# A change to a kernel

A Trainium2 kernel in Tile. Each change is traced through the code before it is run; then its result is given, and at the end why.

## The inputs

From the reference program:

~~~python
kernel_name = 'mk_cond_seq_d2_seqx_r2_9f001e'
~~~

The reference program's inputs, by name, type and shape:

~~~text
x: float32 [8, 512, 512]
cond_1024: float32 [8, 512]
mask_BxSxSx11_ik0: int32 [8, 512, 512, 11]
L0_cond_W_self: float32 [512, 1024]
L0_cond_b_self: float32 [512]
L0_cond_w_bias: float32 [11]
L0_cond_b_bias: float32 []
L0_cond_Wq: float32 [2, 512, 512]
L0_cond_bq: float32 [2, 512]
L0_cond_Wk: float32 [2, 512, 512]
L0_cond_bk: float32 [2, 512]
L0_cond_Wout: float32 [2, 16, 32, 512]
L0_cond_bout: float32 [2, 512]
L1_cond_ln_g: float32 [512]
L1_cond_ln_b: float32 [512]
L1_cond_Wg: float32 [512, 512]
L1_cond_bg: float32 [512]
L1_cond_Wb: float32 [512, 512]
L1_cond_bb: float32 [512]
L1_cond_Wqkv: float32 [1536, 512]
L1_cond_bqkv: float32 [1536]
L1_cond_Wp: float32 [512, 512]
L1_cond_bp: float32 [512]
L1_cond_W1: float32 [2048, 512]
L1_cond_b1: float32 [2048]
L1_cond_W2: float32 [512, 2048]
L1_cond_b2: float32 [512]
~~~

## The kernel

This version passes the check below. Parts that the changes do not touch are left out, as marked.

~~~python
import math
from contextlib import ExitStack
import concourse.bass as bass
import concourse.tile as tile
from concourse import mybir
from concourse.masks import make_identity
from concourse._compat import with_exitstack
F32 = mybir.dt.float32
BF16 = mybir.dt.bfloat16
I32 = mybir.dt.int32
AF = mybir.ActivationFunctionType
ALU = mybir.AluOpType
AX = mybir.AxisListType
PSUM = bass.MemoryType.PSUM
DRAM = bass.MemoryType.DRAM
B, N, F = 8, 512, 512
P = 128
C = N // P
H = 16
DH = F // H
HG = H // 4
NG = 20
D2 = 2 * NG
HM = H * D2
KB = HM // P
L = 11
BH = B // 2
MH = BH * NG
BIG = 9000000000000000.0
EPS = 1e-05
COLS = ["bk0", "bk1", "bq0", "bq1", "bg", "bb", "ln_g", "ln_b", "b_q", "b_k", "b_v"]
ROW_BP, ROW_BOUT, ROW_SELF = 0, 1, 3
@with_exitstack
def graph_then_self_attention(ctx: ExitStack, tc: tile.TileContext, x, cond_t, adj, w_self_t, wq, wk_t,
                              wout_t, wg_t, wb_t, wqkv_t, wp_t, cols, rows, edge, out):
    nc = tc.nc
    def blocks(ap):
        return ap.rearrange("(c p) f -> p c f", p=P)
    const = ctx.enter_context(tc.tile_pool(name="const", bufs=1))
    dram = ctx.enter_context(tc.tile_pool(name="dram", bufs=1, space=DRAM))
    ident = const.tile([P, P], F32, name="ident")
    make_identity(nc, ident)
    vec = const.tile([P, len(COLS), C], F32, name="vec")
    col = {name: vec[:, i, :] for i, name in enumerate(COLS)}
    edge_bc = const.tile([P, L + 1], F32, name="edge_bc")
    minus_half = const.tile([P, C], F32, name="minus_half")
    nc.vector.memset(minus_half, -0.5)
    gates_t = const.tile([P, 2, C, B], F32, name="gates_t")
    gates = dram.tile([B, 2, F], F32, name="gates")
    mid = dram.tile([B, N, F], F32, name="mid")
    c_d = dram.tile([B, 6, F], BF16, name="c_d")
    q_d = dram.tile([B, 3, HM], BF16, name="q_d")
    vo_d = dram.tile([B, 2, NG, F], F32, name="vo_d")
    with ExitStack() as l0:
        w0 = l0.enter_context(tc.tile_pool(name="w0", bufs=1))
        xp = l0.enter_context(tc.tile_pool(name="xp", bufs=3))
        two = l0.enter_context(tc.tile_pool(name="two", bufs=2))
        three = l0.enter_context(tc.tile_pool(name="three", bufs=3))
        pro = l0.enter_context(tc.tile_pool(name="pro", bufs=1))
        wring = l0.enter_context(tc.tile_pool(name="wring", bufs=4))
        ps = l0.enter_context(tc.tile_pool(name="ps0", bufs=4, space=PSUM))
        ps_p = l0.enter_context(tc.tile_pool(name="ps_p", bufs=2, space=PSUM))
        l0.enter_context(tc.manual_schedule())
        def bank(name):
            return ps.tile([P, 512], F32, tag="bank", name=name)
        def pair(name):
            return ps_p.tile([P, 2, 512], F32, tag="pair", name=name)
        def weight(name, src):
# ... lines 69 to 95 stand in the diff
            at = c * P + i * (P // 2)
            for b in range(BH):
                (nc.gpsimd if half == 0 else nc.sync).dma_start(a1[NG * b:NG * (b + 1)], adj[BH * half + b, 0:NG, at:at + P // 2, :])
# ... lines 99 to 132 stand in the diff
            for i in range(2):
                nc.tensor.transpose(pt[:, i * P:i * P + MH], both[:, i, :], ident[:MH, :MH])
            for i, dst in enumerate((mask1, add1)):
                nc.scalar.copy(dst[:, BH * half:BH * (half + 1), c, :],
                               pt[:, i * P:i * P + MH].rearrange("p (b m) -> p b m", b=BH))
        def three_terms(src, terms, rest):
            left = src
            for i in range(3):
                nc.vector.tensor_copy(terms[:, i], left)
# ... lines 142 to 158 stand in the diff
            nc.vector.tensor_reduce(sums[:parts], src, AX.X, ALU.add)
            lt = two.tile([P, n, 6], F32, tag=f"lt{n}", name=f"lt_{name}")
            nc.gpsimd.memset(lt, 1.0)
            nc.vector.tensor_scalar(lt[:parts, :, 0:3], sums[:parts].to_broadcast([parts, n, 3]), 0.0, None, ALU.not_equal)
            LT[name] = lt
        def live_rows(parts, n, dst, name):
            lt = LT[name]
            pl = bank(f"pl_{name}")
# ... lines 167 to 180 stand in the diff
                VT[b] = two.tile([P, C, N], F32, tag="vt", bufs=1, name=f"vt_{b}")
            pv = bank(f"pv_{b}_{f}")
# ... lines 183 to 230 stand in the diff
                for g in (2 * g2, 2 * g2 + 1):
# ... lines 232 to 297 stand in the diff
                r, end = h * D2, (h + 1) * D2
                while r < end:
                    i = r // P
                    to = min(end, (i + 1) * P)
                    at = DH * h - 96 * i
                    nc.sync.dma_start(vo[r - i * P:to - i * P, b % 2, i, at:at + DH],
# ... lines 304 to 316 stand in the diff
            m0, s0 = (t[:, 2 * i:2 * i + 2].rearrange("p c m -> p (c m)") for t in A0[b])
            edges(A0[b, i].rearrange("p c (m l) -> p (c m) l", l=L), P, 2 * NG, m0, s0, "e0")
        def outgoing(b):
            m0, s0 = A0[b]
            MASK[b] = two.tile([P, C, 2, NG], F32, tag="mask", name=f"mask_{b}")
            ADD[b] = two.tile([P, C, 2, NG], F32, tag="add", name=f"add_{b}")
            for d, (m, s) in enumerate(((m0, s0), (mask1[:, b], add1[:, b]))):
                nc.gpsimd.tensor_copy(MASK[b][:, :, d, :], m)
                far = two.tile([P, C, NG], F32, tag="far", bufs=1, name=f"far_{b}_{d}")
                nc.gpsimd.tensor_scalar(far, m, 1.0, BIG, ALU.subtract, ALU.mult)
                nc.gpsimd.tensor_tensor(ADD[b][:, :, d, :], s, far, ALU.add)
        T, WT = {}, {}
        def scores0(b, c):
            cut = slice(c * P, (c + 1) * P)
            pss = pair(f"pss_{b}_{c}")
            for i in range(2):
                on = slice(i * HM // 2, (i + 1) * HM // 2)
                o = pss[:, i, :HM // 2]
                for k in range(C):
                    nc.tensor.matmul(o, SF[b][:, k, cut], KQ[b][:, k, on], start=(k == 0), stop=False)
                nc.tensor.matmul(o, ones_b, QR[b][:, on], start=False, stop=True)
            t = three.tile([P, H, D2], F32, tag="t", name=f"t_{b}_{c}")
            nh = H // 2
            for i in range(2):
                nc.vector.tensor_tensor(t[:, i * nh:(i + 1) * nh], pss[:, i, :HM // 2].rearrange("p (h e) -> p h e", h=nh),
                                        MASK[b][:, c, None].rearrange("p o d m -> p o (d m)").to_broadcast([P, nh, D2]), ALU.mult)
            nc.gpsimd.tensor_tensor(t, t, ADD[b][:, c, None].rearrange("p o d m -> p o (d m)").to_broadcast([P, H, D2]), ALU.add)
            T[b, c] = t
        def exps0(b, c):
            t = T[b, c]
            tv = t.rearrange("p h (d m) -> p (h d) m", d=2)
            top = three.tile([P, 2 * H, 1], F32, tag="top", name=f"top_{b}_{c}")
            nc.vector.tensor_reduce(top, tv, AX.X, ALU.max)
            nc.gpsimd.tensor_tensor(tv, tv, top.to_broadcast([P, 2 * H, NG]), ALU.subtract)
            nc.scalar.activation(tv, tv, AF.Exp)
        def normalize0(b, c):
            tv = T[b, c].rearrange("p h (d m) -> p (h d) m", d=2)
            den = three.tile([P, 2 * H, 1], F32, tag="den", name=f"den_{b}_{c}")
            nc.vector.tensor_reduce(den, tv, AX.X, ALU.add)
            nc.vector.reciprocal(den, den)
            nc.gpsimd.tensor_tensor(tv, tv, den.to_broadcast([P, 2 * H, NG]), ALU.mult)
        def turn_weights(b, c):
            flat = T[b, c].rearrange("p h e -> p (h e)")
            pt = pair(f"ptw_{b}_{c}").rearrange("p a n -> p (a n)")
            for i in range(KB):
                nc.tensor.transpose(pt[:, i * P:(i + 1) * P], flat[:, i * P:(i + 1) * P], ident)
            wt = two.tile([P, KB, P], F32, tag="wt", name=f"wt_{b}_{c}")
            nc.scalar.copy(wt, pt[:, :KB * P].rearrange("p (i n) -> p i n", i=KB))
            WT[b, c] = wt
        def result0(b, c):
            cut = slice(c * P, (c + 1) * P)
            po = bank(f"po_{b}_{c}")
            for g in range(HG):
                nc.tensor.matmul(po[:, g * P:(g + 1) * P], SF[b][:, g, cut], ident, is_transpose=True, start=(g == 0), stop=False)
            for i in range(KB):
                nc.tensor.matmul(po[:, 96 * i:96 * i + P], WT[b, c][:, i, :], vo[:, b % 2, i, :], start=False, stop=(i == KB - 1))
            nc.vector.scalar_tensor_tensor(X[b][:, c, :], po, 0.0, X[b][:, c, :], ALU.max, ALU.add)
            nc.scalar.dma_start(mid[b, c * P:(c + 1) * P, :], X[b][:, c, :])
        def gate_vectors():
            pg = bank("pg")
            for i, (src, name) in enumerate(((wg_t, "wg"), (wb_t, "wb"))):
                w = weight(name, src)
                for f in range(C):
                    at = (i * C + f) * B
                    for k in range(C):
                        nc.tensor.matmul(pg[:, at:at + B], w[:, k, f * P:(f + 1) * P], cond_sb[:, k, :],
                                         start=(k == 0), stop=(k == C - 1))
            gb = pro.tile([P, 2, C, B], F32, name="gb")
            for i, name in enumerate(("bg", "bb")):
                nc.vector.tensor_tensor(gb[:, i], pg[:, i * C * B:(i + 1) * C * B].rearrange("p (c b) -> p c b", b=B),
                                        col[name].unsqueeze(2).to_broadcast([P, C, B]), ALU.add)
            for i, name in enumerate(("ln_g", "ln_b")):
                nc.vector.tensor_tensor(gates_t[:, i], gb[:, 0], col[name].unsqueeze(2).to_broadcast([P, C, B]), ALU.mult)
            nc.vector.tensor_tensor(gates_t[:, 1], gates_t[:, 1], gb[:, 1], ALU.add)
            for i in range(2):
                pr = bank(f"pr_{i}")
                for f in range(C):
                    nc.tensor.transpose(pr[:B, f * P:(f + 1) * P], gates_t[:, i, f, :], ident)
# ... lines 395 to 428 stand in the diff
                normalize0(*slots[n + 1])
# ... lines 430 to 437 stand in the diff
                    exps0(*slots[n + 2])
            if c == 2 and b + 2 < B:
                live_of(b + 2)
# ... lines 441 to 446 stand in the diff
                if b + 1 < B:
                    outgoing(b + 1)
                    load_vo(b + 1)
                if b + 2 < B:
# ... lines 451 to 469 stand in the diff
    zp = ctx.enter_context(tc.tile_pool(name="zp", bufs=1, reuse_waits="tile"))
    hp = ctx.enter_context(tc.tile_pool(name="hp", bufs=2, reuse_waits="tile"))
    qkp = ctx.enter_context(tc.tile_pool(name="qkp", bufs=1, reuse_waits="tile"))
    vp = ctx.enter_context(tc.tile_pool(name="vp", bufs=2, reuse_waits="tile"))
    aop = ctx.enter_context(tc.tile_pool(name="aop", bufs=6, reuse_waits="tile"))
    gp = ctx.enter_context(tc.tile_pool(name="gp", bufs=1, reuse_waits="tile"))
    op = ctx.enter_context(tc.tile_pool(name="op", bufs=2, reuse_waits="tile"))
    ep = ctx.enter_context(tc.tile_pool(name="ep", bufs=8, reuse_waits="tile"))
    tp = ctx.enter_context(tc.tile_pool(name="tp", bufs=8, reuse_waits="tile"))
    small = ctx.enter_context(tc.tile_pool(name="small", bufs=4, reuse_waits="tile"))
    ps_s = ctx.enter_context(tc.tile_pool(name="ps_s1", bufs=2, space=PSUM))
    ps_g = ctx.enter_context(tc.tile_pool(name="ps_g1", bufs=3, space=PSUM))
    ps_a = ctx.enter_context(tc.tile_pool(name="ps_a1", bufs=1, space=PSUM))
    def bank(name):
        return ps_g.tile([P, 512], F32, tag="bank", name=name)
    wqkv = [w1.tile([P, C, F], F32, tag=f"wqkv{i}", name=f"wqkv{i}") for i in range(3)]
    for i in range(3):
        nc.sync.dma_start(wqkv[i], blocks(wqkv_t[i]))
    wp = w1.tile([P, C, F], F32, name="wp")
    nc.sync.dma_start(wp, blocks(wp_t))
    bp_bc = w1.tile([P, F], F32, name="bp_bc")
    nc.sync.dma_start(bp_bc, rows[ROW_BP].partition_broadcast(P))
    X, Z, HT, Q, K, V, AO, GATE, STATS = {}, {}, {}, {}, {}, {}, {}, {}, {}
    def statistics(src, name):
        st = small.tile([P, 6], F32, tag="st", name=f"st_{name}")
        nc.vector.bn_stats(st, src)
        mv = small.tile([P, 2], F32, tag="mv", name=f"mv_{name}")
        nc.vector.bn_aggr(mv, st)
        nc.vector.tensor_scalar(mv[:, 1:2], mv[:, 1:2], EPS, None, ALU.add)
        nc.gpsimd.tensor_tensor(mv[:, 1:2], mv[:, 1:2], minus_half[:, 0:1], ALU.pow)
        STATS[name] = mv
    def value_bias():
        bv = zp.tile([P, C, P], F32, tag="z", name="bv")
        nc.vector.tensor_scalar(bv, col["b_v"].unsqueeze(2).to_broadcast([P, C, P]), att_scale, None, ALU.mult)
        pb = bank("pbv")
        for k in range(C):
            nc.tensor.matmul(pb, bv[:, k, :], wp[:, k, :], start=(k == 0), stop=(k == C - 1))
        nc.vector.tensor_tensor(bp_bc, pb, bp_bc, ALU.add)
    def fetch(b):
        X[b] = xq.tile([P, C, F], F32, tag="xq", name=f"xq_{b}")
        nc.sync.dma_start(X[b], blocks(mid[b]))
    def norm_stats(b, c):
        statistics(X[b][:, c, :], f"{b}_{c}")
    def norm(b, c):
        if c == 0:
            Z[b] = zp.tile([P, C, F], F32, tag="z", name=f"z_{b}")
        mv = STATS[f"{b}_{c}"]
        nc.vector.tensor_scalar(Z[b][:, c, :], X[b][:, c, :], mv[:, 0:1], mv[:, 1:2], ALU.subtract, ALU.mult)
        nc.gpsimd.tensor_tensor(X[b][:, c, :], X[b][:, c, :], bp_bc, ALU.add)
    def turn(b, f):
        if f == 0:
            HT[b] = hp.tile([P, C, N], F32, tag="ht", name=f"ht_{b}")
        pz = bank(f"pz_{b}_{f}")
        for c in range(C):
            nc.tensor.transpose(pz[:, c * P:(c + 1) * P], Z[b][:, c, f * P:(f + 1) * P], ident)
        nc.scalar.activation(HT[b][:, f, :], pz, AF.Identity, bias=gates_t[:, 1, f, b:b + 1], scale=gates_t[:, 0, f, b:b + 1])
    class Group:
        def __init__(self, name, stationary, moving, after):
            self.name, self.stationary, self.moving, self.after = name, stationary, moving, after
        def half(self, n):
            if n == 0:
                self.out = bank(self.name)
# ... lines 532 to 535 left out
    def q_or_k(b, i, f):
        def after(out):
            dst = qkp.tile([P, N], F32, tag=f"{'qk'[i]}{(HG * b + f) % 5}", name=f"{'qk'[i]}_{b}_{f}")
# ... lines 539 to 565 left out
    def scores(n):
        b, g, c = steps[n]
        S[n] = [ps_s.tile([P, 2, N], F32, tag="s", name=f"s_{n}_{pair}") for pair in range(2)]
        for j in range(4):
            on = slice(DH * j, DH * (j + 1))
            nc.tensor.matmul(S[n][j // 2][:, j % 2, :], Q[b, g][on, c * P:(c + 1) * P], K[b, g][on, :], start=True, stop=True)
    def tops(n):
        TOP[n] = small.tile([P, 4], F32, tag="top", name=f"top_{n}")
        DEN[n] = small.tile([P, 4], F32, tag="den", name=f"den_{n}")
        for pair in range(2):
            nc.vector.tensor_reduce(TOP[n][:, 2 * pair:2 * pair + 2], S[n][pair], AX.X, ALU.max, negate=True)
    def exps(n):
        E[n] = []
        for j in range(4):
            e = ep.tile([P, N], F32, tag="e", name=f"e_{n}_{j}")
            nc.scalar.activation(e, S[n][j // 2][:, j % 2, :], AF.Exp, bias=TOP[n][:, j:j + 1], accum_out=DEN[n][:, j:j + 1])
            E[n].append(e)
    def normalize(n, pair):
        at = slice(2 * pair, 2 * pair + 2)
        nc.vector.reciprocal(DEN[n][:, at], DEN[n][:, at])
        for j in (2 * pair, 2 * pair + 1):
            nc.gpsimd.tensor_scalar(E[n][j], E[n][j], DEN[n][:, j:j + 1], att_scale, ALU.mult, ALU.mult)
    def turn_probs(n, j):
        pt = bank(f"pt1_{n}_{j}")
        for k in range(C):
            nc.tensor.transpose(pt[:, k * P:(k + 1) * P], E[n][j][:, k * P:(k + 1) * P], ident)
        et = ET[n, j] = tp.tile([P, C, P], F32, tag="et", name=f"et_{n}_{j}")
        (nc.scalar.copy if j < 2 else nc.vector.tensor_copy)(et, pt.rearrange("p (k n) -> p k n", k=C))
    def weigh(n):
        b, g, c = steps[n]
        if c == 0:
            PAO[b, g] = ps_a.tile([P, 512], F32, tag="pao", name=f"pao_{b}_{g}")
        for k in range(C):
            for j in range(4):
                h = 4 * g + j
                nc.tensor.matmul(PAO[b, g][DH * j:DH * (j + 1), c * P:(c + 1) * P], V[b][:, k, DH * h:DH * (h + 1)],
                                 ET[n, j][:, k, :], start=(k == 0), stop=(k == C - 1))
        if c == C - 1:
            AO[b, g] = aop.tile([P, N], F32, tag="ao", name=f"ao_{b}_{g}")
            nc.scalar.copy(AO[b, g], PAO[b, g])
    def group_of(b, at):
        own = {0: (0, 1), 1: (1, 1), 3: (0, 2), 5: (1, 2), 7: (0, 3), 9: (1, 3)}
        if at in own:
            return q_or_k(b, *own[at])
        if at < 9:
            return project(b - 1, at // 2 - 1) if b > 0 else None
        if b + 1 == B:
            return None
        return q_or_k(b + 1, at - 10, 0) if at < 12 else value(b + 1, at - 12)
    with tc.manual_schedule():
        for b in range(3):
            fetch(b)
        value_bias()
        for c in range(C):
            norm_stats(0, c)
        for c in range(C):
            norm(0, c)
        for f in range(C):
            turn(0, f)
        for group in [q_or_k(0, 0, 0), q_or_k(0, 1, 0)] + [value(0, c) for c in range(C)]:
            group.half(0)
            group.half(1)
        scores(0)
        tops(0)
        exps(0)
        for pair in range(2):
            normalize(0, pair)
        for n, (b, g, c) in enumerate(steps):
# ... lines 634 to 646 stand in the diff
                group.half(0)
            if more:
                normalize(n + 1, 0)
            for j in (2, 3):
                turn_probs(n, j)
            if more:
                normalize(n + 1, 1)
            if b > 0 and at in (3, 5, 7, 9):
                finish(b - 1, (at - 3) // 2)
            if group:
                group.half(1)
            if b == 0 and at < 5 or 11 <= at < 16 and b + 2 < B:
                ahead, i = (1, at) if at < 5 else (b + 2, at - 11)
                if i > 0:
                    norm(ahead, i - 1)
                if i < C:
                    norm_stats(ahead, i)
            if 6 <= at < 10 and b + 1 < B:
                turn(b + 1, at - 6)
            if at == 9 and b > 0 and b + 2 < B:
                fetch(b + 2)
        weigh(len(steps) - 1)
        for c in range(C):
            group = project(B - 1, c)
            group.half(0)
            group.half(1)
        for c in range(C):
            finish(B - 1, c)
def kernel(**inputs):
    import numpy as np
    import concourse.bacc as bacc
    from concourse.bass_utils import run_bass_kernel_spmd
# ... lines 679 to 681 left out
    bqkv = a["L1_cond_bqkv"].reshape(F, 3)
# ... lines 683 to 687 left out
    for d in range(2):
        vectors[f"bk{d}"] = a["L0_cond_bk"][d]
        vectors[f"bq{d}"] = a["L0_cond_bq"][d]
    arrays = {
        "x": a["x"],
        "cond_t": a["cond_1024"].T,
        "adj": a["mask_BxSxSx11_ik0"],
        "w_self_t": a["L0_cond_W_self"].T,
        "wq": a["L0_cond_Wq"],
        "wk_t": a["L0_cond_Wk"].transpose(0, 2, 1),
        "wout_t": a["L0_cond_Wout"].reshape(2, F, F).transpose(0, 2, 1),
        "wg_t": a["L1_cond_Wg"].T,
        "wb_t": a["L1_cond_Wb"].T,
        "wqkv_t": a["L1_cond_Wqkv"].reshape(F, 3, F).transpose(1, 2, 0),
        "wp_t": a["L1_cond_Wp"].T,
        "cols": np.concatenate([columns(vectors[name]) for name in COLS], axis=1),
        "rows": np.concatenate([a["L1_cond_bp"][None], a["L0_cond_bout"], a["L0_cond_b_self"][None]], axis=0),
        "edge": np.concatenate([a["L0_cond_w_bias"], a["L0_cond_b_bias"].reshape(1)]),
# ... lines 706 to 712 left out
    args.append(nc.dram_tensor("out", (B, N, F), F32, kind="ExternalOutput").ap())
# ... lines 714 to 717 left out
~~~

## The check

Each version is built for the chip and then run in the instruction-level simulator with its race detector on. The run must end, and the outputs must be finite and agree with the reference within bounds. A version can fail by a data race, a semaphore race, a deadlock, NaN or inf, wrong values, a read of memory that it has not written, or a refusal by the build. The simulator fills memory that was never written with NaN and refuses most reads of bytes that still belong to an earlier tile. Tile gives a tile its slot at its first write; tiles of one tag take their slots in the order in which the code first writes them, while other ready work may be reordered; a deadlock over slots is found when the kernel is built. The race detector takes semaphore waits and drains, with what follows from them, as order. Queue order serves between TensorE's matmuls and transposes, except in the row-tile case below; on another engine it does not order a compute instruction's write after an earlier compute instruction's read, whatever the distance. It also counts as data races, when nothing orders them, two engines on one PSUM bank and 32-partition quadrant, reads included; two matmuls from different row tiles of one tiling mode into one bank and quadrant; and two Pool instructions in which different Q7 cores both read or both write the same 16 partitions, the cores being counted from each operand's start partition. A wait on an engine's compute instruction covers its earlier compute instructions. Most reads of SBUF or PSUM bytes last written under another tensor's name are refused, padding included.

## Change 1, to the kernel above

~~~diff
--- before.py
+++ after.py
@@ -69,27 +69,28 @@
             t = wring.tile([P, C, F], F32, tag="w", name=name)
             nc.sync.dma_start(t, blocks(src))
             return t
-        cond_sb = pro.tile([P, C, B], F32, name="cond_sb")
-        nc.sync.dma_start(cond_sb, blocks(cond_t))
         x_kv = wring.tile([MH, 2, F], F32, tag="w", name="x_kv")
-        for i in range(2):
+        for i, queue in enumerate((nc.scalar, nc.sync)):
             for b in range(BH):
-                nc.sync.dma_start(x_kv[NG * b:NG * (b + 1), i, :], x[BH * i + b, 0:NG, :])
-        wc = weight("wc", w_self_t[F:2 * F, :])
+                queue.dma_start(x_kv[NG * b:NG * (b + 1), i, :], x[BH * i + b, 0:NG, :])
         ws = w0.tile([P, C, F], F32, name="ws")
         nc.sync.dma_start(ws, blocks(w_self_t[0:F, :]))
-        nc.sync.dma_start(vec, cols.rearrange("p (k c) -> p k c", c=C))
-        nc.sync.dma_start(edge_bc, edge.partition_broadcast(P))
-        def room(name):
-            return w0.tile([P, 3 * C * HM], F32, tag="kq3", name=name)
-        early = room("early")
+        cond_sb = pro.tile([P, C, B], F32, name="cond_sb")
+        nc.scalar.dma_start(cond_sb, blocks(cond_t))
+        wc = wring.tile([P, C, F], F32, tag="w", name="wc")
+        nc.scalar.dma_start(wc, blocks(w_self_t[F:2 * F, :]))
+        early = two.tile([P, C * N], F32, tag="sf", name="early")
         cw = early[:B + 1, 0:F]
-        nc.sync.dma_start(cw[B:B + 1, :], rows[ROW_SELF:ROW_SELF + 1, :])
+        nc.scalar.dma_start(cw[B:B + 1, :], rows[ROW_SELF:ROW_SELF + 1, :])
         X = {}
         def load_x(b):
             X[b] = xp.tile([P, C, F], F32, tag="x", name=f"x_{b}")
             nc.sync.dma_start(X[b], blocks(x[b]))
         load_x(0)
+        nc.sync.dma_start(vec, cols.rearrange("p (k c) -> p k c", c=C))
+        nc.sync.dma_start(edge_bc, edge.partition_broadcast(P))
+        def room(name):
+            return w0.tile([P, 3 * C * HM], F32, tag="kq3", name=name)
         A1, WK = {}, {}
         def load_a1(half, c, i):
             a1 = pro.tile([MH, P // 2, L], I32, tag="a1", bufs=4, name=f"a1_{half}_{c}_{i}")
@@ -99,34 +100,37 @@
             A1[half, c, i] = a1
         for d in range(2):
             WK[d] = weight(f"wk{d}", wk_t[d])
-        for n in range(C):
-            load_a1(0, n // 2, n % 2)
-        ones = const.tile([1, P], F32, name="ones")
-        nc.vector.memset(ones, 1.0)
-        ones_b = const.tile([3, P], BF16, name="ones_b")
-        nc.vector.memset(ones_b, 1.0)
+        ones_b = const.tile([P, P], BF16, name="ones_b")
+        nc.vector.memset(ones_b, 0.0)
+        nc.vector.memset(ones_b[0:3, :], 1.0)
+        Q_ROW, C_ROW, LIVES = ([w0.tile([P, n], BF16, tag=f"{name}_{i}", name=f"{name}_{i}") for i in range(2)]
+                               for name, n in (("q_row", HM), ("c_row", F), ("live", N)))
+        for t in Q_ROW + C_ROW + LIVES:
+            nc.gpsimd.memset(t, 0.0)
         head = pro.tile([P, 4], F32, name="head")
         nc.vector.memset(head, 0.0)
         for j in range(4):
             nc.vector.memset(head[DH * j:DH * (j + 1), j:j + 1], 1.0)
         def edges(src, parts, n, mask, bias, tag):
-            total = pro.tile([P, n], F32, tag=f"{tag}_total", name=f"{tag}_total") if tag == "e1" else \
-                two.tile([P, n], F32, tag=f"{tag}_total", bufs=1, name=f"{tag}_total")
+            total = pro.tile([P, n], F32, tag=f"{tag}_total", bufs=2, name=f"{tag}_total")
+            weighted = src.bitcast(F32)
             nc.vector.tensor_reduce(total[:parts], src, AX.X, ALU.add)
             nc.vector.tensor_scalar(mask, total[:parts], 0.0, None, ALU.is_gt)
-            prod = pro.tile([P, n, L], F32, tag=f"{tag}_prod", name=f"{tag}_prod") if tag == "e1" else \
-                two.tile([P, n, L], F32, tag=f"{tag}_prod", bufs=1, name=f"{tag}_prod")
-            nc.vector.tensor_tensor(prod[:parts], src, edge_bc[:parts, None, 0:L].to_broadcast([parts, n, L]), ALU.mult)
-            nc.vector.tensor_reduce(total[:parts], prod[:parts], AX.X, ALU.add)
+            nc.vector.tensor_tensor(weighted, src, edge_bc[:parts, None, 0:L].to_broadcast([parts, n, L]), ALU.mult)
+            nc.vector.tensor_reduce(total[:parts], weighted, AX.X, ALU.add)
             nc.vector.tensor_scalar(bias, total[:parts], edge_bc[:parts, L:L + 1], None, ALU.add)
+        vo = w0.tile([P, 2, KB, P], F32, name="vo")
+        nc.gpsimd.memset(vo, 0.0)
+        for n in range(C):
+            load_a1(0, n // 2, n % 2)
         mask1 = w0.tile([P, B, C, NG], F32, name="mask1")
         add1 = w0.tile([P, B, C, NG], F32, name="add1")
         BOTH = {}
-        def incoming_edges(half, c):
-            both = BOTH[half, c] = pro.tile([MH, 2, P], F32, tag="both", bufs=2, name=f"both_{half}_{c}")
-            for i in range(2):
-                at = slice(i * P // 2, (i + 1) * P // 2)
-                edges(A1[half, c, i], MH, P // 2, both[:, 0, at], both[:, 1, at], "e1")
+        def incoming_edges(half, c, i):
+            if i == 0:
+                BOTH[half, c] = pro.tile([MH, 2, P], F32, tag="both", bufs=2, name=f"both_{half}_{c}")
+            both, at = BOTH[half, c], slice(i * P // 2, (i + 1) * P // 2)
+            edges(A1[half, c, i], MH, P // 2, both[:, 0, at], both[:, 1, at], "e1")
         def incoming(half, c):
             both = BOTH[half, c]
             pt = bank(f"pt_{half}_{c}")
@@ -142,17 +146,6 @@
                 if i < 2:
                     nc.vector.tensor_tensor(rest, left, terms[:, i], ALU.subtract)
                     left = rest
-        pcw = bank("pcw")
-        for k in range(C):
-            nc.tensor.matmul(pcw[:B, :], cond_sb[:, k, :], wc[:, k, :], start=(k == 0), stop=(k == C - 1))
-        nc.scalar.copy(cw[:B, :], pcw[:B, :])
-        c_terms = early[:B + 1, 2 * F:2 * F + 3 * F // 2].bitcast(BF16).rearrange("p (i n) -> p i n", i=3)
-        three_terms(cw, c_terms, early[:B + 1, F:2 * F])
-        nc.scalar.dma_start(c_d[:, 0:3, :], c_terms[0:B])
-        nc.scalar.dma_start(c_d[:, 3:6, :].rearrange("b i n -> b (i n)").unsqueeze(0),
-                            c_terms[B:B + 1].rearrange("p i n -> p (i n)").unsqueeze(1).to_broadcast([1, B, 3 * F]))
-        c_all = two.tile([P, C * N], F32, tag="sf", name="c_all")[:6].bitcast(BF16).rearrange("p (b n) -> p b n", n=F)[:, :B]
-        nc.scalar.dma_start(c_all, c_d.rearrange("b i n -> i b n"))
         LT = {}
         def live_sums(src, parts, n, name):
             sums = two.tile([P, n, 1], F32, tag=f"sums{n}", name=f"sums_{name}")
@@ -167,14 +160,6 @@
             for c in range(n):
                 nc.tensor.transpose(pl[:6, c * parts:(c + 1) * parts], lt[:parts, c, :], ident[:parts, :parts])
             nc.scalar.copy(dst, pl[:6, :n * parts])
-        vtk = three.tile([P, C, 2 * MH], F32, tag="t", name="vtk")
-        for i in range(2):
-            pv = bank(f"pvk_{i}")
-            for f in range(C):
-                nc.tensor.transpose(pv[:, f * MH:(f + 1) * MH], x_kv[:, i, f * P:(f + 1) * P], ident[:MH, :MH])
-            (nc.scalar.copy if i else nc.vector.tensor_copy)(
-                vtk[:, :, i * MH:(i + 1) * MH], pv[:, :C * MH].rearrange("p (f m) -> p f m", f=C))
-        live_kv = pro.tile([6, 2 * MH], BF16, name="live_kv")
         VT, LIVE, SF, CR, QR = {}, {}, {}, {}, {}
         def turn_x(b, f):
             if f == 0:
@@ -183,48 +168,106 @@
             for c in range(C):
                 nc.tensor.transpose(pv[:, c * P:(c + 1) * P], X[b][:, c, f * P:(f + 1) * P], ident)
             nc.scalar.copy(VT[b][:, f, :], pv)
+        def c_row(b):
+            CR[b], LIVE[b] = C_ROW[b % 2], LIVES[b % 2]
+            nc.sync.dma_start(CR[b][0:6, :], c_d[b])
         def live_of(b):
-            CR[b] = two.tile([6, F], BF16, tag="c_row", name=f"c_row_{b}")
-            nc.sync.dma_start(CR[b], c_d[b])
-            LIVE[b] = two.tile([6, N], BF16, tag="live", name=f"live_{b}")
-            live_rows(P, C, LIVE[b], f"{b}")
-        def self_feat(b, f):
-            if f == 0:
+            c_row(b)
+            live_rows(P, C, LIVE[b][0:6, :], f"{b}")
+        def self_feat(b, blocks_of_f):
+            if 0 in blocks_of_f:
                 SF[b] = two.tile([P, C, N], F32, tag="sf", name=f"sf_{b}")
-            psf = bank(f"psf_{b}_{f}")
-            cut = slice(f * P, (f + 1) * P)
-            for k in range(C):
-                nc.tensor.matmul(psf, ws[:, k, cut], VT[b][:, k, :], start=(k == 0), stop=False)
-            nc.tensor.matmul(psf, CR[b][:, cut], LIVE[b], start=False, stop=True)
-            (nc.scalar.copy if f % 2 else nc.vector.tensor_copy)(SF[b][:, f, :], psf)
-        live_sums(x_kv, MH, 2, "kv")
-        live_sums(X[0], P, C, "0")
-        WO = {d: weight(f"wo{d}", wout_t[d]) for d in range(2)}
+            psf = {f: bank(f"psf_{b}_{f}") for f in blocks_of_f}
+            for f in blocks_of_f:
+                for k in range(C):
+                    nc.tensor.matmul(psf[f], ws[:, k, f * P:(f + 1) * P], VT[b][:, k, :], start=(k == 0), stop=False)
+            for f in blocks_of_f:
+                nc.tensor.matmul(psf[f], CR[b][:, f * P:(f + 1) * P], LIVE[b], start=False, stop=True)
+                (nc.scalar.copy if f % 2 or b == 0 else nc.vector.tensor_copy)(SF[b][:, f, :], psf[f])
+        A0 = {}
+        def load_a0(b):
+            QR[b] = Q_ROW[b % 2]
+            nc.sync.dma_start(QR[b][0:3, :], q_d[b])
+            for i in range(2):
+                A0[b, i] = two.tile([P, 2, NG * L], I32, tag="a0", name=f"a0_{b}_{i}")
+                nc.sync.dma_start(A0[b, i], adj[b, i * N // 2:(i + 1) * N // 2, 0:NG, :].rearrange("(c p) m l -> p c (m l)", p=P))
+        vtk = three.tile([P, C, 2 * MH], F32, tag="t", name="vtk")
+        for i in range(2):
+            pv = bank(f"pvk_{i}")
+            for f in range(C):
+                nc.tensor.transpose(pv[:, f * MH:(f + 1) * MH], x_kv[:, i, f * P:(f + 1) * P], ident[:MH, :MH])
+            (nc.scalar.copy if i else nc.vector.tensor_copy)(
+                vtk[:, :, i * MH:(i + 1) * MH], pv[:, :C * MH].rearrange("p (f m) -> p f m", f=C))
+        sums_kv = pro.tile([MH, 2], F32, name="sums_kv")
+        nc.vector.tensor_reduce(sums_kv, x_kv, AX.X, ALU.add)
+        own = pro.tile([MH, BH], F32, name="own")
+        nc.vector.tensor_reduce(own, ident[:MH, :MH].rearrange("p (b m) -> p b m", b=BH), AX.X, ALU.add)
+        nc.vector.tensor_scalar(sums_kv, sums_kv, 0.0, None, ALU.not_equal)
+        lt_kv = pro.tile([MH, 2, B + 1], F32, name="lt_kv")
+        nc.vector.memset(lt_kv, 0.0)
+        nc.vector.memset(lt_kv[:, :, B:B + 1], 1.0)
+        for i in range(2):
+            nc.vector.tensor_scalar(lt_kv[:, i, BH * i:BH * (i + 1)], own, sums_kv[:, i:i + 1], None, ALU.mult)
         sfk = pro.tile([P, C, 2 * MH], F32, name="sfk")
         psk = [pair(f"psk_{i}") for i in range(2)]
         for f in range(C):
             o = psk[f // 2][:, f % 2, :2 * MH]
-            cut = slice(f * P, (f + 1) * P)
             for k in range(C):
-                nc.tensor.matmul(o, ws[:, k, cut], vtk[:, k, :], start=(k == 0), stop=False)
+                nc.tensor.matmul(o, ws[:, k, f * P:(f + 1) * P], vtk[:, k, :], start=(k == 0), stop=False)
+        live_kv = pro.tile([B + 1, 2 * MH], BF16, name="live_kv")
+        pl = bank("pl_kv")
+        for i in range(2):
+            nc.tensor.transpose(pl[:B + 1, i * MH:(i + 1) * MH], lt_kv[:, i, :], ident[:MH, :MH])
+        nc.scalar.copy(live_kv, pl[:B + 1, :2 * MH])
+        pcw = bank("pcw")
+        for k in range(C):
+            nc.tensor.matmul(pcw[:B, :], cond_sb[:, k, :], wc[:, k, :], start=(k == 0), stop=(k == C - 1))
+        nc.scalar.copy(cw[:B, :], pcw[:B, :])
+        c_terms = early[:B + 1, 2 * F:2 * F + 3 * F // 2].bitcast(BF16).rearrange("p (i n) -> p i n", i=3)
+        three_terms(cw, c_terms, early[:B + 1, F:2 * F])
+        nc.sync.dma_start(c_d[:, 0:3, :], c_terms[0:B])
+        nc.sync.dma_start(c_d[:, 3:6, :].rearrange("b i n -> b (i n)").unsqueeze(0),
+                          c_terms[B:B + 1].rearrange("p i n -> p (i n)").unsqueeze(1).to_broadcast([1, B, 3 * F]))
+        c_row(0)
+        prep = room("prep")
+        WO = [prep[:, d * C * F:(d + 1) * C * F].rearrange("p (c f) -> p c f", c=C) for d in range(2)]
+        for d in range(2):
+            nc.sync.dma_start(WO[d], blocks(wout_t[d]))
+        bout = prep[:MH, 2 * C * F:2 * C * F + 2 * F].rearrange("p (d f) -> p d f", d=2)
+        nc.sync.dma_start(bout, rows[ROW_BOUT:ROW_BOUT + 2, :].partition_broadcast(MH))
+        WQ = {(d, 0): weight(f"wq{d}_0", wq[d]) for d in range(2)}
+        load_a0(0)
+        for b in (1, 2):
+            load_x(b)
+        live_sums(X[0], P, C, "0")
         for f in range(C):
             turn_x(0, f)
-        live_rows(MH, 2, live_kv, "kv")
-        live_of(0)
-        incoming_edges(0, 0)
         for f in range(C):
-            for b in range(B):
-                at = slice(b * NG, (b + 1) * NG)
-                nc.tensor.matmul(psk[f // 2][:, f % 2, at], c_all[:, b, f * P:(f + 1) * P], live_kv[:, at],
-                                 start=False, stop=(b == B - 1))
+            for i in range(3):
+                nc.tensor.matmul(psk[f // 2][:, f % 2, :2 * MH], c_terms[:, i, f * P:(f + 1) * P], live_kv,
+                                 start=False, stop=(i == 2))
             if f % 2:
                 nc.scalar.copy(sfk[:, f - 1:f + 1, :], psk[f // 2][:, :, :2 * MH])
+        live_rows(P, C, LIVES[0][0:6, :], "0")
+        for n in range(C):
+            incoming_edges(0, n // 2, n % 2)
+        for n in range(C, 2 * C):
+            load_a1(0, n // 2, n % 2)
+        for f in (0, 2):
+            self_feat(0, (f, f + 1))
+        for c in (0, 1):
+            incoming(0, c)
         kt = pro.tile([P, 2, HG, 2 * MH], F32, name="kt")
-        later = room("later")
-        bout = later[:1, 4 * HM * 2:4 * HM * 2 + 2 * F].rearrange("p (d n) -> p d n", d=2)
-        nc.sync.dma_start(bout, rows[ROW_BOUT:ROW_BOUT + 2, :].unsqueeze(0))
+        made = two.tile([P, C, HM], F32, tag="kq1", name="made").rearrange("p c m -> p (c m)")
         nk = B * HG * D2
-        kqb = later[:4, 0:nk]
+        kqb = made[:4, 0:nk]
+        scale = 1.0 / math.sqrt(DH)
+        bks = pro.tile([P, 2, HG], F32, name="bks")
+        bqh = pro.tile([P, 2, HG, 4], F32, name="bqh")
+        for d in range(2):
+            nc.vector.tensor_scalar(bks[:, d, :], col[f"bk{d}"], scale, None, ALU.mult)
+            for g in range(HG):
+                nc.vector.tensor_scalar(bqh[:, d, g, :], head, col[f"bq{d}"][:, g:g + 1], None, ALU.mult)
         for d in range(2):
             for g2 in range(2):
                 pk = pair(f"pk_{d}_{g2}")
@@ -232,66 +275,54 @@
                     o = pk[:, g % 2, :2 * MH]
                     for k in range(C):
                         nc.tensor.matmul(o, WK[d][:, k, g * P:(g + 1) * P], sfk[:, k, :], start=(k == 0), stop=(k == C - 1))
-                    nc.vector.tensor_scalar(kt[:, d, g, :], o, col[f"bk{d}"][:, g:g + 1], 1.0 / math.sqrt(DH), ALU.add, ALU.mult)
-        WQ = {(d, 0): weight(f"wq{d}_0", wq[d]) for d in range(2)}
-        for b in (1, 2):
-            load_x(b)
+                    nc.scalar.activation(kt[:, d, g, :], o, AF.Identity, bias=bks[:, d, g:g + 1], scale=scale)
         for d in range(2):
-            bqh = pro.tile([P, HG, 4], F32, tag="bqh", bufs=2, name=f"bqh_{d}")
-            for g in range(HG):
-                nc.vector.tensor_scalar(bqh[:, g, :], head, col[f"bq{d}"][:, g:g + 1], None, ALU.mult)
             pb = pair(f"pb_{d}")
             for g in range(HG):
-                nc.tensor.matmul(pb[:4, g // 2, (g % 2) * 2 * MH:(g % 2 + 1) * 2 * MH], bqh[:, g, :], kt[:, d, g, :],
+                nc.tensor.matmul(pb[:4, g // 2, (g % 2) * 2 * MH:(g % 2 + 1) * 2 * MH], bqh[:, d, g, :], kt[:, d, g, :],
                                  start=True, stop=True)
-            self_feat(0, 2 * d)
             for g in range(HG):
                 nc.scalar.copy(kqb.rearrange("p (b g e) -> p b g e", b=B, g=HG)[:, :, g, d * NG:(d + 1) * NG],
                                pb[:4, g // 2, (g % 2) * 2 * MH:(g % 2 + 1) * 2 * MH].rearrange("p (b m) -> p b m", b=B))
-        q_terms = later[:4, 2 * nk:2 * nk + 3 * nk // 2].bitcast(BF16).rearrange("p (i n) -> p i n", i=3)
-        three_terms(kqb, q_terms, later[:4, nk:2 * nk])
-        for f in (1, 3):
-            self_feat(0, f)
+        terms = two.tile([P, C, HM], F32, tag="kq1", name="q_terms").rearrange("p c m -> p (c m)")
+        q_terms = terms[:4, 0:3 * nk // 2].bitcast(BF16).rearrange("p (i n) -> p i n", i=3)
+        three_terms(kqb, q_terms, made[:4, nk:2 * nk])
         for i in range(3):
             for j in range(4):
-                nc.scalar.dma_start(q_d[:, i].rearrange("b (g j e) -> b g j e", g=HG, j=4)[:, :, j, :].unsqueeze(0),
+                nc.sync.dma_start(q_d[:, i].rearrange("b (g j e) -> b g j e", g=HG, j=4)[:, :, j, :].unsqueeze(0),
                                   q_terms[j:j + 1, i, :].rearrange("p (b g e) -> p b g e", b=B, g=HG))
         KQ = {}
-        def keys(half):
-            wq_sb = [WQ[d, half] for d in range(2)]
-            most = room(f"kq3_{half}").rearrange("p (b f e) -> p b f e", b=3, f=C)
-            last = two.tile([P, C, HM], F32, tag="kq1", name=f"kq1_{half}")
-            for i in range(3):
-                KQ[BH * half + i] = most[:, i]
-            KQ[BH * half + 3] = last
-            n = 0
-            for f in range(C):
-                for d in range(2):
-                    pq = [pair(f"pq_{half}_{f}_{d}_{i}") for i in range(2)]
-                    for g in range(HG):
-                        for j in range(4):
-                            on = slice(DH * j, DH * (j + 1))
-                            nc.tensor.matmul(pq[j // 2][:, j % 2, g * MH:(g + 1) * MH], wq_sb[d][on, g, f * P:(f + 1) * P],
-                                             kt[on, d, g, half * MH:(half + 1) * MH], start=True, stop=True)
-                    for j in range(4):
-                        src = pq[j // 2][:, j % 2, :HG * MH].rearrange("p (g b m) -> p g b m", g=HG, b=BH)
-                        n += 1
-                        copy = nc.scalar.copy if n % 2 else nc.vector.tensor_copy
-                        copy(most[:, :, f, :].rearrange("p b (g j e) -> p g j b e", g=HG, j=4)[:, :, j, :, d * NG:(d + 1) * NG],
-                             src[:, :, 0:3, :])
-                        copy(last[:, f, :].rearrange("p (g j e) -> p g j e", g=HG, j=4)[:, :, j, d * NG:(d + 1) * NG],
-                             src[:, :, 3, :])
-        vo = w0.tile([P, 2, KB, P], F32, name="vo")
-        nc.gpsimd.memset(vo, 0.0)
+        def keys(half, f, d):
+            if f == 0 and d == 0:
+                most = room(f"kq3_{half}").rearrange("p (b f e) -> p b f e", b=3, f=C)
+                last = two.tile([P, C, HM], F32, tag="kq1", name=f"kq1_{half}")
+                for i in range(3):
+                    KQ[BH * half + i] = most[:, i]
+                KQ[BH * half + 3] = last
+                KQ[half, "most"] = most
+            most, last = KQ[half, "most"], KQ[BH * half + 3]
+            name = f"pq_{half}_{f}_{d}"
+            pq = [bank(f"{name}_{j}") for j in range(4)] if d else [t[:, j] for t in (pair(name), pair(f"{name}_")) for j in range(2)]
+            for g in range(HG):
+                for j in range(4):
+                    on = slice(DH * j, DH * (j + 1))
+                    nc.tensor.matmul(pq[j][:, g * MH:(g + 1) * MH], WQ[d, half][on, g, f * P:(f + 1) * P],
+                                     kt[on, d, g, half * MH:(half + 1) * MH], start=True, stop=True)
+            for j in range(4):
+                src = pq[j][:, :HG * MH].rearrange("p (g b m) -> p g b m", g=HG, b=BH)
+                copy = nc.scalar.copy if j % 2 else nc.vector.tensor_copy
+                copy(most[:, :, f, :].rearrange("p b (g j e) -> p g j b e", g=HG, j=4)[:, :, j, :, d * NG:(d + 1) * NG],
+                     src[:, :, 0:3, :])
+                copy(last[:, f, :].rearrange("p (g j e) -> p g j e", g=HG, j=4)[:, :, j, d * NG:(d + 1) * NG],
+                     src[:, :, 3, :])
         def out_weights(d, half):
             pw = bank(f"pw_{d}_{half}")
             for k in range(C):
-                nc.tensor.matmul(pw[:MH, :], sfk[:, k, half * MH:(half + 1) * MH], WO[d][:, k, :], start=(k == 0), stop=False)
-            nc.tensor.matmul(pw[:MH, :], ones[:, :MH], bout[:, d, :], start=False, stop=True)
+                nc.tensor.matmul(pw[:MH, :], sfk[:, k, half * MH:(half + 1) * MH], WO[d][:, k, :], start=(k == 0), stop=(k == C - 1))
             vot = pro.tile([MH, F], F32, tag="vot", bufs=2, name=f"vot_{d}_{half}")
-            nc.scalar.copy(vot, pw[:MH, :])
+            nc.vector.tensor_tensor(vot, pw[:MH, :], bout[:, d, :], ALU.add)
             for b in range(BH):
-                nc.scalar.dma_start(vo_d[BH * half + b, d], vot[NG * b:NG * (b + 1), :])
+                nc.gpsimd.dma_start(vo_d[BH * half + b, d], vot[NG * b:NG * (b + 1), :])
         def load_vo(b):
             src = vo_d[b].rearrange("d m f -> (d m) f")
             for h in range(H):
@@ -304,13 +335,6 @@
                                       src[r - h * D2:to - h * D2, DH * h:DH * (h + 1)])
                     r = to
         MASK, ADD = {}, {}
-        A0 = {}
-        def load_a0(b):
-            QR[b] = two.tile([3, HM], BF16, tag="q_row", name=f"q_row_{b}")
-            nc.sync.dma_start(QR[b], q_d[b])
-            for i in range(2):
-                A0[b, i] = two.tile([P, 2, NG * L], I32, tag="a0", name=f"a0_{b}_{i}")
-                nc.sync.dma_start(A0[b, i], adj[b, i * N // 2:(i + 1) * N // 2, 0:NG, :].rearrange("(c p) m l -> p c (m l)", p=P))
         def outgoing_edges(b, i):
             if i == 0:
                 A0[b] = [two.tile([P, C, NG], F32, tag=f"a0_{k}", bufs=1, name=f"a0_{k}_{b}") for k in range(2)]
@@ -395,34 +419,30 @@
                 gate_rows = pro.tile([B, F], F32, tag="vot", bufs=2, name=f"gate_rows_{i}")
                 nc.scalar.copy(gate_rows, pr[:B, :])
                 nc.sync.dma_start(gates[:, i, :], gate_rows)
+        for n in range(C, 2 * C):
+            incoming_edges(0, n // 2, n % 2)
         for d in range(2):
             for half in range(2):
                 out_weights(d, half)
-        incoming_edges(0, 1)
-        for n in range(C, 2 * C):
-            load_a1(0, n // 2, n % 2)
-        keys(0)
-        for f in range(C):
-            turn_x(1, f)
-        for c in (0, 1):
-            incoming(0, c)
-        for c in (2, 3):
-            incoming_edges(0, c)
-        live_sums(X[1], P, C, "1")
         for c in (2, 3):
             incoming(0, c)
-        load_vo(0)
-        load_a0(0)
         for i in range(2):
             outgoing_edges(0, i)
         outgoing(0)
+        for f in range(C):
+            for d in range(2):
+                keys(0, f, d)
+        load_vo(0)
         load_a0(1)
-        live_of(1)
+        live_sums(X[1], P, C, "1")
         slots = [(b, c) for b in range(B) for c in range(C)]
         for slot in slots[:2]:
             scores0(*slot)
             exps0(*slot)
         normalize0(*slots[0])
+        for f in range(C):
+            turn_x(1, f)
+        live_of(1)
         for n, (b, c) in enumerate(slots):
             turn_weights(b, c)
             if n + 1 < len(slots):
@@ -430,8 +450,8 @@
             if n + 2 < len(slots):
                 scores0(*slots[n + 2])
             for i in range(2):
-                if c < 2 and b + 1 < B:
-                    self_feat(b + 1, 2 * c + i)
+                if i == 0 and c < 2 and b + 1 < B:
+                    self_feat(b + 1, (2 * c, 2 * c + 1))
                 if c >= 2 and b + 2 < B:
                     turn_x(b + 2, 2 * (c - 2) + i)
                 if i == 0 and n + 2 < len(slots):
@@ -441,6 +461,8 @@
             result0(b, c)
             if c < 2 and b + 1 < B:
                 outgoing_edges(b + 1, c)
+            for i in {(0, 2): (0,), (0, 3): (1,), (1, 2): (2,), (1, 3): (3,), (2, 2): (4, 5), (2, 3): (6, 7)}.get((b, c), ()):
+                incoming_edges(1, i // 2, i % 2)
             if c == 0 and b + 2 < B:
                 live_sums(X[b + 2], P, C, f"{b + 2}")
             if c == 1:
@@ -451,19 +473,18 @@
                     load_a0(b + 2)
             if c == C - 1 and b + 3 < B:
                 load_x(b + 3)
-            if b < 2:
-                if c % 2 == 0:
-                    for i in range(2):
-                        load_a1(1, 2 * b + c // 2, i)
-                else:
-                    incoming_edges(1, 2 * b + c // 2)
-            if 1 <= b <= 2 and c % 2 == 0:
-                incoming(1, 2 * (b - 1) + c // 2)
+            if (b, c) in ((0, 0), (1, 3)):
+                for n in range(C):
+                    load_a1(1, 2 * b + n // 2, n % 2)
+            if (b, c) in ((1, 0), (2, 0), (3, 0)):
+                for half_c in {1: (0,), 2: (1,), 3: (2, 3)}[b]:
+                    incoming(1, half_c)
             if b == 2 and c == 0:
                 gate_vectors()
                 WQ.update({(d, 1): weight(f"wq{d}_1", wq[d]) for d in range(2)})
-            if b == 3 and c == 1:
-                keys(1)
+            if n in (10, 11, 12, 13):
+                for d in range(2):
+                    keys(1, n - 10, d)
     att_scale = 1.0 / math.sqrt(F)
     w1 = ctx.enter_context(tc.tile_pool(name="w1", bufs=1, reuse_waits="tile"))
     xq = ctx.enter_context(tc.tile_pool(name="xq", bufs=3, reuse_waits="tile"))
@@ -634,13 +655,13 @@
             at = n % 16
             group = group_of(b, at)
             more = n + 1 < len(steps)
+            if n > 0:
+                weigh(n - 1)
             if more:
                 scores(n + 1)
                 tops(n + 1)
             for j in (0, 1):
                 turn_probs(n, j)
-            if n > 0:
-                weigh(n - 1)
             if more:
                 exps(n + 1)
             if group:
~~~

### Trace

1. The hunks in order.
 - Loads: `x_kv` splits over the scalar and sync queues; `cond_sb`, `wc` and the row of `cw` move to scalar; `early` moves from tag "kq3" to "sf" (2 slots).
 - Constants: `ones` goes; `ones_b` becomes [128,128]; `Q_ROW`, `C_ROW`, `LIVES` become persistent pairs of [128, n] tiles, zeroed on Pool. `edges` works in place through `src.bitcast(F32)`. `vo` moves up; `incoming_edges` takes (half, c, i).
 - The `pcw`, `c_terms`, `c_d` block moves down; `c_all` goes.
 - `self_feat` takes two blocks; `load_a0` moves up; `live_kv` is built with 9 rows; `psk` takes three `c_terms` matmuls.
 - `prep` (tag "kq3") holds `WO` and `bout`; `WQ` loads, `load_a0(0)`, `load_x(1)` and `load_x(2)` follow.
 - `kt` comes from ScalarE; `made` and `q_terms` use tag "kq1"; the `q_d` stores move to sync.
 - `keys` becomes one (f, d) piece per call; `out_weights` adds `bout` on VectorE.
 - The order before the slot loop, the `load_a1`/`incoming` schedule in it, and `weigh(n - 1)` in layer 1 move.

2. Tag "w", 4 slots. First writes run `x_kv`, `wc`, `wk0`, `wk1`, then `wq0_0`, `wq1_0`, later `wg`, `wb`, `wq0_1`, `wq1_1`. `wq0_0` needs `x_kv` released: its readers, the `pvk` transposes and `tensor_reduce(sums_kv, x_kv, ...)`, stand earlier. `wq1_0` needs `wc`: its `pcw` matmuls stand earlier. `wg` and `wb` follow the `pk` matmuls on `WK`. No slot cycle arises here.

3. Tag "sf". `early` takes the first slot and `sf_0` the second; `sf_1` needs `early` back. The last readers of `early` are the `c_d` stores and the `psk` matmuls, all before the slot loop. Inside it, `cw` spans floats 0..511, `rest` 512..1023, `c_terms` 1024..1791, below 2048. That fits.

4. The new `live_kv`. `own[p, b]` sums 20 columns of the identity, so it is 1 where p // 20 = b. `lt_kv[:, i, 4i:4i+4]` is `own` times the live flag, and column 8 is 1. Transposed, `pl[:9, i*80:(i+1)*80]` gives for each of 160 columns one indicator and a one. `c_terms` has 9 partitions: rows 0..7 the condition terms, row 8 the self bias. Three bf16 terms summed give the former six-row product, so the values are right. Each `psk` f owns its bank, so the delayed accumulation keeps its bits until then; no other `start` enters those banks, since both pair slots are held.

5. The 128-row contraction. Could an unwritten row enter? `ones_b` is zeroed, then rows 0..2 set; the three tile pairs are memset over [P, n], and only rows 0:3 or 0:6 are rewritten. Rows 3..127 contribute 0 × 0. Rows 0..2 of `Q_ROW` then depend wholly on what the DMA from `q_d` brings.

6. Who writes `q_d` before it is read? The new helper is

 `QR[b] = Q_ROW[b % 2]` and `nc.sync.dma_start(QR[b][0:3, :], q_d[b])`.

 Its first call, `load_a0(0)`, stands directly after `WQ = {(d, 0): weight(...)}` and before `for b in (1, 2): load_x(b)`. The only stores to `q_d` are

 `nc.sync.dma_start(q_d[:, i].rearrange(...)[:, :, j, :].unsqueeze(0), q_terms[j:j + 1, i, :]...)`,

 which come after `psk` is finished, `kt` made, `pb` copied to `kqb`, and `three_terms(kqb, q_terms, ...)` run. All 12 of those stores follow in program order. In the old code `load_a0(0)` stood after `load_vo(0)`, behind the stores.

7. Does anything order or repair that? Dependencies are drawn from accesses in traced order, so the read of `q_d[0]` has no earlier writer to wait for; the later stores would at most wait for the read. Both are on the sync queue, and the load is issued first. Is `Q_ROW[0]` filled again for b = 0? The later list has `load_vo(0)`, then `load_a0(1)`, which writes `Q_ROW[1]`; the next write of `Q_ROW[0]` is `load_a0(2)`, in slot (0, 1). `scores0(0, 0)` reads `QR[0]` before that. So b = 0 takes its query-bias rows from DRAM never written: 3 × 640 bf16 values. `q_d` is a `dram.tile` with no other producer, and the kernel inputs do not fill it.

8. The same question for `c_d`. `c_row(0)` loads `c_d[0]` after both `c_d` stores on sync, with Tile's dependency between them. That one is ordered.

9. Reuse of `Q_ROW[b % 2]`. In slot (0, 1), n = 1, `scores0(*slots[3])` = (0, 3) is issued before `load_a0(2)`, so all four reads of `QR[0]` precede the overwrite. For b = 5, n = 21, `scores0(5, 3)` again precedes `load_a0(7)`. That holds.

10. `edges` in place. `tensor_reduce` reads the integers first; then `tensor_tensor(weighted, src, ...)` writes each element over its own word, and the second reduction reads `weighted`. The tile is reloaded only as a new "a1" or "a0" tile.

11. Tag "a1", 4 buffers: (0, n = 0..3), then n = 4..7 after `incoming_edges` of 0..3; (1, 0..1) at slot (0, 0) after n = 4..7 are consumed; (1, 2..3) at (1, 3) after `incoming_edges` 0..3 of half 1. "both": c = 2 at slot (2, 2) follows `incoming(1, 0)` at (1, 0); c = 3 follows `incoming(1, 1)` at (2, 0). No cycle.

12. `keys`: with d = 0 it takes two pairs, with d = 1 four banks, the full depth of each, freed by copies that follow. `kq3_0` waits for `prep`, whose readers in `out_weights` precede it; `kq1_0` waits for `made`, read by `three_terms` earlier. In layer 1, `weigh(n - 1)` earlier still follows `turn_probs(n - 1, j)` of the previous trip.

13. Weighing. Slots, banks and the in-place edges come out in order. The reordered `load_a0(0)` does not: its first DMA fetches `q_d[0]` ahead of every store to it, on every schedule. The expected first failure is that read of unwritten memory; if the copy were let through, NaN would follow in `pss` for b = 0, since both are one fault seen at different points. The forecast is a refused read.

Verdict before the run: it reads memory that it has not written, or goes out of bounds (chance of passing: 3 in 100).

### Result

The version produced NaN or inf.

~~~text
NonfiniteError: q_d_73 has 1920 nan elements, 100%
~~~

## Trying a fix

Steps 6 and 7 found this fault. The 1920 NaN elements of `q_d_73` are the 3 × 640 of `q_d[0]`, read by `load_a0(0)`. A repair must read them after the 12 stores; splitting that read off leaves the early `adj` loads in place.

~~~diff
--- before.py
+++ after.py
@@ -186,7 +186,10 @@
                 (nc.scalar.copy if f % 2 or b == 0 else nc.vector.tensor_copy)(SF[b][:, f, :], psf[f])
         A0 = {}
-        def load_a0(b):
+        def q_row(b):
             QR[b] = Q_ROW[b % 2]
             nc.sync.dma_start(QR[b][0:3, :], q_d[b])
+        def load_a0(b):
+            if b > 0:
+                q_row(b)
             for i in range(2):
                 A0[b, i] = two.tile([P, 2, NG * L], I32, tag="a0", name=f"a0_{b}_{i}")
@@ -292,4 +295,5 @@
                 nc.sync.dma_start(q_d[:, i].rearrange("b (g j e) -> b g j e", g=HG, j=4)[:, :, j, :].unsqueeze(0),
                                   q_terms[j:j + 1, i, :].rearrange("p (b g e) -> p b g e", b=B, g=HG))
+        q_row(0)
         KQ = {}
         def keys(half, f, d):
~~~

The read of `q_d[0]` now follows all 12 stores in program order, so Tile makes it wait for them, and it precedes `scores0(0, 0)`. Every later `load_a0` still fetches its own row. No tile or slot is added, and the stores wait only for work placed earlier, so no deadlock should arise. The remaining risk is a second fault, such as a race in the moved schedule, that the NaN stop hid. Chance of passing: 85 in 100.

The patched version passed the check.

The run confirms that the patch closes the NaN read and that no second fault stood behind it in the simulator; the patched version was not run on a chip. It cures the fault: `q_row(0)` now follows the stores, so Tile has writers for it to wait on. The early `adj` loads stay; only the early query-row load goes. Moving `load_a0(0)` whole behind the stores would also order the read, giving up that early start.

## Why change 1 failed

The rule is Tile's: dependencies follow traced order, so a read traced before the stores to its source does not wait for them. The check supplies the NaN fill of unwritten memory. Before the change `load_a0(0)` stood behind the stores. On a chip (not run) the load would fetch whatever those DRAM bytes held for batch 0's query-bias rows, so its scores could come out wrong.

The trace in hindsight. The cause and the place were right; the form of the stop differed. Steps 6 and 7 decided it.

Step 13's "a refused read" came in the form of a NaN stop: the message is a NonfiniteError on `q_d_73` itself, so NaN was met at the load's source, before any `pss`.

Step 5 is too wide in "Rows 3..127 contribute 0 × 0": that holds for `ones_b` with `Q_ROW`; `C_ROW` and `LIVES` carry data in rows 3..5, and zeros begin at row 6.

To carry over. When a read is moved earlier, alone or inside a helper that bundles several loads, check each load's source separately: where the kernel itself writes that source, as with the DRAM tile `q_d`, the stores to the bytes read must be traced before the moved read, because dependencies follow traced order.
